# A change to a kernel

A Trainium2 kernel in Tile. Each change is traced through the code before it is run; then its result is given, and at the end why.

## The inputs

From the reference program:

~~~python
kernel_name = 'mk_adj_resnorm_d4_adj_512_b3d574'
~~~

The reference program's inputs, by name, type and shape:

~~~text
x: float32 [3327, 512]
adj: int32 [3327, 3327]
L0_gnn_W: float32 [8, 512, 64]
L0_gnn_a: float32 [8, 128]
L1_gnn_W_nb: float32 [512, 512]
L1_gnn_b_nb: float32 [512]
L1_gnn_W_line: float32 [512, 512]
L1_gnn_b_line: float32 [512]
L2_gnn_W: float32 [512, 512]
L2_gnn_a: float32 [1, 8, 128]
L3_gnn_W: float32 [512, 512]
L3_gnn_a: float32 [256, 1]
~~~

## The kernel

This version passes the check below. Parts that the changes do not touch are left out, as marked.

~~~python
from contextlib import ExitStack
import concourse.bass as bass
import concourse.tile as tile
from concourse import mybir
from concourse._compat import with_exitstack
F32 = mybir.dt.float32
F32R = mybir.dt.float32r
BF = mybir.dt.bfloat16
F8 = mybir.dt.float8e4
I32 = mybir.dt.int32
AF = mybir.ActivationFunctionType
ALU = mybir.AluOpType
AX = mybir.AxisListType
PSUM = bass.MemoryType.PSUM
DRAM = bass.MemoryType.DRAM
P = 128
LN_EPS = 1e-5
ALPHA = 0.2
NEIGHBOURS = 64.0
RCLAMP = 82.0
STEP = float(2 ** 40)
def _row_pieces(n):
    return [(0, n)] if n % 16 == 0 else [(0, n // 16 * 16), (n // 16 * 16, n)]
@with_exitstack
def kernel_body(
    ctx: ExitStack,
    tc: tile.TileContext,
    x: bass.AP,
    adjT: bass.AP,
    w0: bass.AP, w0T: bass.AP, a0: bass.AP,
    wnT: bass.AP, bn: bass.AP, wlT: bass.AP, bl: bass.AP,
    w2: bass.AP, w2T: bass.AP, a2: bass.AP,
    w3: bass.AP, w3T: bass.AP, a3: bass.AP,
    out: bass.AP,
):
    nc = tc.nc
    N, F = x.shape
    NT = (N + P - 1) // P
    NP = NT * P
    LAST = N - (NT - 1) * P
    FC = F // P
    NS = F // P
    HALF = NT // 2
    FW = F // 2
    assert F == 512 and NT % 2 == 0 and N < NP and NT < 32
    IW = HALF * P
    NA = (HALF + 1) // 2
    WA, WB = NA * P, IW - NA * P
    CUTS = ((0, WA // 2), (WA // 2, WA), (WA, WA + WB // 2), (WA + WB // 2, IW))
    assert WA // 2 <= 512
    PIECES = (0, 48, 72, 32)
    EARLY = 10
    QUADS = [(s, min(4, HALF - s)) for s in range(0, HALF, 4)]
    ctx.enter_context(tc.manual_schedule(engines={mybir.EngineType.PE}))
    const = ctx.enter_context(tc.tile_pool(name="const", bufs=1))
    dram = ctx.enter_context(tc.tile_pool(name="dram", bufs=1, space=DRAM))
    qp = ctx.enter_context(tc.tile_pool(name="q", bufs=2, space=PSUM))
    ident = const.tile([P, P], F32, name="ident")
    nc.gpsimd.memset(ident, 0.0)
    nc.gpsimd.affine_select(out=ident, in_=ident, compare_op=ALU.not_equal, fill=1.0, base=0,
                            pattern=[[-1, P]], channel_multiplier=1)
    upto = const.tile([P, P], BF, name="upto")
    nc.gpsimd.memset(upto, 1.0)
    nc.gpsimd.affine_select(out=upto, in_=upto, compare_op=ALU.is_ge, fill=0.0, base=0,
                            pattern=[[1, P]], channel_multiplier=-1)
    below = const.tile([P, P], BF, name="below")
    nc.gpsimd.memset(below, 1.0)
    for g in range(4):
        nc.gpsimd.affine_select(out=below[32 * g:32 * g + 32, :], in_=below[32 * g:32 * g + 32, :],
                                compare_op=ALU.is_gt, fill=0.0, base=0,
                                pattern=[[1, P]], channel_multiplier=-1)
    onecol = const.tile([P, 63], BF, name="onecol")
    nc.gpsimd.memset(onecol, 0.0)
# ... lines 74 to 85 stand in the diff
    nc.vector.tensor_reduce(c1[:, 0, :], iv[:, :, 0:3], AX.X, ALU.add)
    nc.vector.tensor_reduce(c1[:, 1, :], iv[:, :, 3:6], AX.X, ALU.add)
    nc.vector.tensor_scalar(c1[:, 0, :], c1[:, 0, :], 2.0, None, op0=ALU.mult)
    nc.vector.tensor_scalar(c1[:, 1, :], c1[:, 1, :], -2.0, None, op0=ALU.mult)
    nc.vector.tensor_reduce(c1a, c1.rearrange("p o (k s) -> p o s k", s=4), AX.X, ALU.add)
    wa = {li: const.tile([P, FC, 2 * H], F32, name=f"wa{li}") for li, H in ((2, 8), (3, 4))}
    xsum = const.tile([P, FC, NT], F32, name="xsum")
    rec = const.tile([P, NT, 8], F32, name="rec")
    ctd = dram.tile([NT + 1, NP], BF, name="ctd")
    hd = dram.tile([NP, F], F32, name="hd")
    xid = dram.tile([NP, F], F32, name="xid")
    x2 = dram.tile([NP, F], F32, name="x2")
    x3 = dram.tile([NP, F], F32, name="x3")
    md = dram.tile([NP, NP], F8, name="md")
    mask_at = []
    def load_tile(dst, src, t, eng):
        if src.shape[0] == N and t == NT - 1 and LAST < P:
            nc.gpsimd.memset(dst, 0.0)
            for a, z in _row_pieces(LAST):
                eng.dma_start(out=dst[a:z, :], in_=src[t * P + a:t * P + z, :])
        else:
            eng.dma_start(out=dst, in_=src[t * P:(t + 1) * P, :])
    def store_tile(dst, src, t, eng):
        if dst.shape[0] == N and t == NT - 1 and LAST < P:
            for a, z in _row_pieces(LAST):
                eng.dma_start(out=dst[t * P + a:t * P + z, :], in_=src[a:z, :])
        else:
            eng.dma_start(out=dst[t * P:(t + 1) * P, :], in_=src)
    def load_w(pool, src, name, eng=None):
        t = pool.tile([P, FC, src.shape[1]], F32, name=name)
        (eng or nc.scalar).dma_start(out=t, in_=src.rearrange("(c p) m -> p c m", p=P))
        return t
# ... lines 118 to 123 stand in the diff
        mv = pool.tile([P, 4, 2], F32, name="mv")
        rs = pool.tile([P, 4, 2], F32, name="rs")
# ... lines 126 to 133 stand in the diff
                                       op0=ALU.mult, op1=ALU.mult)
        for s, y in enumerate(ys):
            nc.scalar.activation(y, y, AF.Identity, bias=rs[:, s, 1:2], scale=rs[:, s, 0:1])
    def finish_steps(pool, xin, layer, t0, n, hbufs=6, eng=nc.sync, xbufs=None, xpool=None, ebufs=None, pinned=False,
                     together=False):
        H, D = layer.H, layer.D
        ys, xs, steps = [], [], []
        def load():
            for t in range(t0, t0 + n):
                xr = xpool.tile([P, F], F32, name="xr", tag="hb") if xpool else \
                    pool.tile([P, F], F32, name="xr", bufs=xbufs)
                h = pool.tile([P, F], F32, name="h", bufs=hbufs)
                load_tile(h, hd, t, eng)
                ys.append(h)
                load_tile(xr, xin, t, nc.gpsimd)
                xs.append(xr)
        def divide(s):
            h = ys[s]
            ins = nc.vector.tensor_tensor(h.rearrange("p (h d) -> p h d", h=H), h.rearrange("p (h d) -> p h d", h=H),
                                          rec[:, t0 + s, :H].rearrange("p (h e) -> p h e", e=1).to_broadcast([P, H, D]),
                                          op=ALU.mult)
            if pinned and t0 > 2:
                tc.keep_in_program_order(ins)
            if layer.elu:
                e = pool.tile([P, F], F32, name="e", bufs=ebufs)
                ins = nc.scalar.activation(e, h, AF.Exp)
                if pinned and layer.li == 2 and (t0, s) == (2, 0):
                    tc.keep_in_program_order(ins)
                xs.append(e)
        def add(s):
            h, xr = ys[s], xs[s]
            if layer.elu:
                nc.vector.scalar_tensor_tensor(xr, xs[n + s], 1.0, xr, op0=ALU.min, op1=ALU.add)
                nc.vector.scalar_tensor_tensor(h, h, 0.0, xr, op0=ALU.max, op1=ALU.add)
            else:
                nc.vector.tensor_tensor(h, h, xr, op=ALU.add)
        steps.append(load)
        if pinned or together:
            steps += [lambda s=s: divide(s) for s in range(n)] + [lambda s=s: add(s) for s in range(n)]
        else:
            for s in range(n):
                steps += [lambda s=s: divide(s), lambda s=s: add(s)]
        steps.append(lambda: norm_rows(pool, ys, t0))
        return ys, steps
    def finish(*a):
        ys, steps = finish_steps(*a)
        for f in steps:
            f()
        return ys
    class Layer:
        def __init__(self, li, H, elu):
            self.li, self.H, self.D, self.elu = li, H, F // H, elu
            self.HS = H // NS
            self.first_rows = None
            self.vd = dram.tile([NP, F], F32, name=f"v{li}")
            self.rd = dram.tile([H, NP], F32, name=f"r{li}")
        def columns(self, pool):
            H, li = self.H, self.li
            self.dc = pool.tile([P, NT, H], F32, name=f"dc{li}")
        def more_columns(self, pool):
            H, li = self.H, self.li
            self.rc = pool.tile([P, NT, H], F32, name="rc")
            self.qc = pool.tile([P, NT, H], F32, name="qc")
            self.sc = pool.tile([P, NT, H], F32, name="sc")
            self.bi = pool.tile([P, NT, H], F32, name="bi")
        def piece_columns(self, pool):
            HS = self.HS
            self.sden = pool.tile([P, NT, 88 * HS], BF, name="sden")
            nc.gpsimd.memset(self.sden, 0.0)
            self.sm = pool.tile([P, NT, 32 * HS], BF, name="sm")
            nc.gpsimd.memset(self.sm, 0.0)
        def project1(self, pool, ps, xt, t, blocks=False):
            xT = pool.tile([P, FC, P], F32, name="xT")
            if blocks:
                tc.keep_in_program_order(nc.vector.transpose(xT, xt))
            else:
                pt = ps.tile([P, FC, P], F32, name="pt")
                for c in range(FC):
                    nc.tensor.transpose(pt[:, c, :], xt[:, c * P:(c + 1) * P], ident)
                nc.scalar.copy(xT, pt)
            nc.vector.tensor_reduce(xsum[:, :, t], xT, AX.X, ALU.add)
            return xT
        def project2(self, pool, bank, wsb, xT, t):
            H, D = self.H, self.D
# ... lines 218 to 233 left out
        def mean(self, pool, bank, wsb):
            xm = pool.tile([P, FC], F32, name="xm", bufs=1)
            nc.vector.tensor_reduce(xm, xsum, AX.X, ALU.add)
# ... lines 237 to 247 left out
        def prepare_steps(self, pool, half, tag="rr", bufs=2, pinned=False, early=False):
            H = self.H
            ts = slice(half * HALF, (half + 1) * HALF)
            rc, qc, sc, bi = (a[:, ts, :] for a in (self.rc, self.qc, self.sc, self.bi))
            def clamp():
                ins = nc.vector.tensor_scalar(rc, rc, RCLAMP, -RCLAMP, op0=ALU.min, op1=ALU.max)
                if pinned:
                    tc.keep_in_program_order(ins)
# ... lines 256 to 264 left out
            def scales():
                nc.scalar.activation(qc, qc, AF.Exp, scale=1.0 - ALPHA)
                ins = nc.vector.tensor_scalar(sc.bitcast(I32), qc.bitcast(I32), 0x7F800000, None,
                                              op0=ALU.bitwise_and)
                if early:
                    tc.keep_in_program_order(ins)
                nc.vector.reciprocal(sc, sc)
# ... lines 272 to 280 left out
        def cut_steps(self, pool, half, tag="pc", bufs=1, pinned=False, casts=None):
            H, HS = self.H, self.HS
# ... lines 283 to 286 left out
            def chain(c0):
# ... lines 288 to 294 left out
                ins = cast(pc[:, :, :, c0], dc)
                if pinned and not casts:
                    tc.keep_in_program_order(ins)
                ins = nc.vector.tensor_tensor(rest, dc, pc[:, :, :, c0], op=ALU.subtract)
                if pinned and casts:
                    tc.keep_in_program_order(ins)
# ... lines 301 to 330 left out
        def weights(self, tp, yp, j, h, rb, i0, lo=0, w=IW, pinned=False):
            t = tp.tile([P, IW], F32, name="t")
            ins = nc.vector.scalar_tensor_tensor(t[:, :w], rb[:, lo:lo + w], self.qc[:, j, h:h + 1],
                                                 mask_at[0](j, i0 + lo, w), op0=ALU.max, op1=ALU.mult)
            if pinned:
                tc.keep_in_program_order(ins)
            y = yp.tile([P, IW], F8, name="y")
            nc.scalar.activation(y[:, :w], t[:, :w], AF.Sigmoid, bias=self.bi[:, j, h:h + 1],
                                 scale=self.sc[:, j, h:h + 1], saturate=False)
            return t, y
        def unit(self, pools, half, s, background, aside, final=None, ending=None, following=None):
            H, D, HS = self.H, self.D, self.HS
# ... lines 343 to 352 left out
            def den(j0, ys):
                def go(c, j, k, e, lhsT, rhs, w_, last):
# ... lines 355 to 358 left out
                    seen.add((kk, c))
# ... lines 360 to 450 left out
            if not by_pe:
# ... lines 452 to 454 left out
                def blocks(c):
# ... lines 456 to 461 left out
                    for o in range(2):
                        nc.vector.tensor_reduce(red[:, :, o, :], dv[:, :, :, 3 * o:3 * o + 3], AX.X, ALU.add)
# ... lines 464 to 466 left out
                def place(eng=nc.gpsimd):
                    pes = yp.tile([P, HALF, 2, 2, NS], F32, name="pes", tag="y")
                    held.append(pes)
                    for kk in range(4):
                        q0, nq = (0, NA) if kk < 2 else (NA, HALF - NA)
                        src = dd[32 * kk:32 * kk + 32, :4 * nq].rearrange("i (q m) x -> m i q x", m=4)
                        for m in range(4):
                            ins = eng.dma_start(out=pes[32 * m:32 * m + 32, q0:q0 + nq, kk % 2]
                                                .rearrange("p q o s -> p q (o s)"), in_=src[m])
                            if end and kk + m == 0:
                                tc.keep_in_program_order(ins)
                def finish_sums():
                    pes = held[0]
                    if HS == 1:
                        tc.keep_in_program_order(
                            nc.vector.tensor_tensor(pes[:, :, 0], pes[:, :, 0], pes[:, :, 1], op=ALU.add))
                    for k in range(HS):
                        ins = nc.vector.scalar_tensor_tensor(r_[:, :, k, ss], pes[:, :, k, 0, ss], 2.0, r_[:, :, k, ss],
                                                             op0=ALU.mult, op1=ALU.mult)
                        if HS > 1:
                            tc.keep_in_program_order(ins)
                        nc.vector.scalar_tensor_tensor(r_[:, :, k, ss], pes[:, :, k, 1, ss], -2.0, r_[:, :, k, ss],
                                                       op0=ALU.mult, op1=ALU.add)
                    nc.vector.reciprocal(rec[:, t0:t0 + HALF, hs], rec[:, t0:t0 + HALF, hs])
# ... lines 491 to 510 left out
            def reciprocals():
                pv = held[0].rearrange("p t o (k s) -> p t o k s", k=HS)
                for k in range(HS):
                    ins = nc.vector.tensor_tensor(r_[:, :, k, ss], pv[:, :, 0, k, ss], rc[:, :, k, ss], op=ALU.mult)
                    if HS == 2:
                        tc.keep_in_program_order(ins)
                    nc.vector.tensor_tensor(r_[:, :, k, ss], pv[:, :, 1, k, ss], r_[:, :, k, ss], op=ALU.add)
                nc.vector.reciprocal(rec[:, t0:t0 + HALF, hs], rec[:, t0:t0 + HALF, hs])
# ... lines 519 to 587 left out
        def last_jobs(self, e, ob, db, pe, slots):
# ... lines 589 to 594 left out
            def transposed(k):
                if k >= len(quads):
                    return
                q0, n = quads[k]
                pt = qp.tile([P, 4, P], F32, name="pt", tag="q")
                for q in range(n):
                    nc.tensor.transpose(pt[:, q, :], ob[:, (q0 + q) * P:(q0 + q + 1) * P], ident)
                takes.append(slots(q0, n, pt, e))
# ... lines 603 to 608 left out
            def reciprocals():
                pe = held[0]
                nc.vector.tensor_tensor(r_, pe[:, :, 0, s], rc, op=ALU.mult)
                nc.vector.tensor_tensor(r_, pe[:, :, 1, s], r_, op=ALU.add)
                nc.vector.reciprocal(r_, r_)
# ... lines 614 to 623 left out
        def attention(self, rp, extra=None, aside=(), later=None, final=None, slots=None):
            with tc.tile_pool(name="at_t", bufs=3 * self.HS, reuse_waits="tile") as tp, \
                    tc.tile_pool(name="at_y", bufs=7, reuse_waits="tile") as yp, \
                    tc.tile_pool(name="at_v", bufs=3, reuse_waits="tile") as vp, \
                    tc.tile_pool(name="at_s", bufs=2, reuse_waits="tile") as sp, \
                    tc.tile_pool(name="at_po", bufs=1, space=PSUM, reuse_waits="tile") as po_p:
# ... lines 630 to 663 left out
    def unit8(self, pools, n, ring, background, aside, ending=None):
# ... lines 665 to 679 left out
        def den(j, y):
            def go(c, k, e, lhsT, rhs, w_, last):
# ... lines 682 to 684 left out
                seen.add((kk, c))
# ... lines 686 to 697 left out
        def weights(j, t, y, k):
# ... lines 699 to 703 left out
            nc.scalar.activation(yo, to, AF.Sigmoid, bias=self.bi[:, j, h:h + 1],
# ... lines 705 to 766 left out
        if not end:
# ... lines 768 to 778 left out
            def reciprocals():
# ... lines 780 to 785 left out
                if u.wide:
                    tmp = sp.tile([P, HALF, 2, NS - 1], F32, name="tmp", tag="hb")
                    tc.keep_in_program_order(
                        nc.vector.tensor_tensor(tmp, pv[:, 0, :, :, slots], self.sm0[:, :, :, u.parity, slots], op=ALU.add))
# ... lines 790 to 795 left out
                for k in range(2):
# ... lines 797 to 799 left out
                    nc.vector.tensor_tensor(r_[:, k], src[:, :, 1, :], r_[:, k], op=ALU.add)
                nc.vector.reciprocal(r_, r_)
            return jobs[:2] + [sums] + jobs[2:4] + [nothing, reciprocals] + jobs[4:]
        for c in range(2):
            ins = nc.vector.transpose(db[:64, c * (WA // 2):(c + 1) * (WA // 2)], pd[c][:64, :WA // 2])
            if c == 0:
                tc.keep_in_program_order(ins)
# ... lines 807 to 809 left out
        for o in range(2):
            nc.vector.tensor_reduce(red[:, :, o, :], dv[:, :, :, 3 * o:3 * o + 3], AX.X, ALU.add)
# ... lines 812 to 814 left out
        def place(pool):
            pes = pool.tile([P, HALF, 2, 2, NS], F32, name="pes", tag="pes", bufs=1)
            held.append(pes)
            for kk in range(4):
                q0, nq = (0, NA) if kk < 2 else (NA, HALF - NA)
                src = dd[32 * kk:32 * kk + 32, :4 * nq].rearrange("i (q m) x -> m i q x", m=4)
                for m in range(4):
                    ins = nc.sync.dma_start(out=pes[32 * m:32 * m + 32, q0:q0 + nq, kk % 2]
                                            .rearrange("p q o s -> p q (o s)"), in_=src[m])
                    if kk + m == 0:
                        tc.keep_in_program_order(ins)
        for k in range(2):
            nc.vector.tensor_copy(by_head(rec, k), by_head(self.rc, k))
        def finish_sums():
            pes = held[0]
            for k in range(2):
                r_ = by_head(rec, k)
                ab = [pes[:, :, k, o, slots] for o in range(2)]
                for o in range(2):
                    tc.keep_in_program_order(nc.vector.scalar_tensor_tensor(
                        ab[o], ab[o], (2.0, -2.0)[o], self.sm1[:, :, o, k:k + 1], op0=ALU.mult, op1=ALU.add))
                nc.vector.tensor_tensor(r_, ab[0], r_, op=ALU.mult)
                nc.vector.tensor_tensor(r_, ab[1], r_, op=ALU.add)
                nc.vector.reciprocal(r_, r_)
        self.late = [place, lambda pool: finish_sums()]
        return jobs
    def attention8(self, ring, extra, aside, ending):
        with tc.tile_pool(name="at_t", bufs=3, reuse_waits="tile") as tp, \
                tc.tile_pool(name="at_y", bufs=3, reuse_waits="tile") as yp, \
                tc.tile_pool(name="at_v", bufs=3, reuse_waits="tile") as vp, \
                tc.tile_pool(name="at_s", bufs=2, reuse_waits="tile") as sp, \
                tc.tile_pool(name="at_po", bufs=1, space=PSUM, reuse_waits="tile") as po_p:
# ... lines 847 to 864 left out
    def mask_set(raw, t, q, QW, on_act=False):
# ... lines 866 to 869 left out
        if on_act:
            return nc.scalar.activation(dst, raw[:n, :w_], AF.Sigmoid, bias=below0[:n], scale=400.0, saturate=False)
        return nc.vector.tensor_scalar(dst, raw[:n, :w_], 0.0, None, op0=ALU.is_gt, saturate=False)
    def mask_steps(pool, pieces, lag, on_act, pinned, ahead=0):
        held = []
        def step(k):
            if k < len(pieces):
                held.append(mask_load(pool, *pieces[k], nc.scalar if k < ahead else nc.sync))
            if k >= lag:
                ins = mask_set(held[k - lag], *pieces[k - lag], on_act=(k - lag) in on_act)
                if pinned:
                    tc.keep_in_program_order(ins)
# ... lines 882 to 907 left out
    class MaskTiles:
# ... lines 909 to 919 left out
        def load(self, j, half, eng=nc.sync):
            hs = slice(half * IW, (half + 1) * IW)
            ins = eng.dma_start(out=self.tiles[j][:, hs], in_=md[j * P:(j + 1) * P, hs])
            if eng is nc.sync:
                tc.keep_in_program_order(ins)
# ... lines 925 to 927 left out
    def sage(first, first_pool, xin, prev, nxt, wsrc, dst, ring):
# ... lines 929 to 933 left out
        with tc.tile_pool(name="sg_z", bufs=1, reuse_waits="tile") as zp, \
                tc.tile_pool(name="sg_k", bufs=1, reuse_waits="tile") as kpa, \
                tc.tile_pool(name="sg_m", bufs=2, reuse_waits="tile") as mbp, \
                tc.tile_pool(name="sg_c", bufs=3, reuse_waits="tile") as cyp:
# ... lines 938 to 985 left out
            with tc.tile_pool(name="sa_w", bufs=1, reuse_waits="tile") as wp, \
                    tc.tile_pool(name="sa", bufs=2, reuse_waits="tile") as fp, \
                    tc.tile_pool(name="sa_t", bufs=2, reuse_waits="tile") as sp, \
                    tc.tile_pool(name="sa_ps", bufs=2, space=PSUM, reuse_waits="tile") as ps:
# ... lines 990 to 1000 left out
                def step2(xt, xT, t):
# ... lines 1002 to 1010 left out
                    nc.vector.tensor_tensor(xi, pi, blb, op=ALU.add)
                    nc.vector.scalar_tensor_tensor(xi, xi, 0.01, xi, op0=ALU.mult, op1=ALU.max)
                    nc.vector.tensor_tensor(xi, xi, xt, op=ALU.add)
# ... lines 1014 to 1019 left out
                for t0 in range(0, NT, 2):
# ... lines 1021 to 1023 left out
                    if t0 == 8:
# ... lines 1025 to 1030 left out
                        nc.vector.reciprocal(cnt[:, 1, :], cnt[:, 0, :])
# ... lines 1032 to 1056 left out
            with tc.tile_pool(name="sb_w", bufs=1, reuse_waits="tile") as wp, \
                    tc.tile_pool(name="sb_k", bufs=1, reuse_waits="tile") as kpb, \
                    tc.tile_pool(name="sb", bufs=1, reuse_waits="tile") as sp, \
                    tc.tile_pool(name="sb_ps", bufs=1, space=PSUM, reuse_waits="tile") as ps, \
                    tc.tile_pool(name="sb_pk", bufs=1, space=PSUM, reuse_waits="tile") as pkp:
# ... lines 1062 to 1072 left out
                def output(acc, t):
# ... lines 1074 to 1076 left out
                    nc.vector.scalar_tensor_tensor(y, acc, cnt[:, 1, t:t + 1], bnb, op0=ALU.mult, op1=ALU.add)
                    nc.vector.scalar_tensor_tensor(y, y, 0.01, y, op0=ALU.mult, op1=ALU.max)
                    nc.vector.scalar_tensor_tensor(y, y, cnt[:, 2, t:t + 1], xi, op0=ALU.mult, op1=ALU.add)
# ... lines 1080 to 1125 left out
    def third(first):
        with tc.tile_pool(name="col3", bufs=1) as cp:
# ... lines 1128 to 1132 left out
            with tc.tile_pool(name="p_w", bufs=1, reuse_waits="tile") as wp, \
                    tc.tile_pool(name="p", bufs=3, reuse_waits="tile") as pp, \
                    tc.tile_pool(name="p_f", bufs=2, reuse_waits="tile") as fp, \
                    tc.tile_pool(name="p_ps", bufs=2, space=PSUM, reuse_waits="tile") as ps:
# ... lines 1137 to 1159 left out
                        xT = L3.project1(pp, ps, y, t)
                        if s == 0 and groups:
                            ahead, steps = groups.pop(0)
                            for f in steps:
                                f()
                        if pend:
                            L3.project2(pp, bank, wsb, *pend)
                        pend = (xT, t)
                        if t == HALF + 1:
                            L3.prepare(pp, 0)
                            L3.first_rows = L3.rows(rp, 0, 0)
                            L3.cut(pp, 0, "pc", 1, False, True)
                    if t0 == 0:
                        L3.project2(pp, bank, wsb, *pend)
                        pend = None
                L3.project2(pp, bank, wsb, *pend)
                L3.mean(pp, bank, wsb)
            with tc.tile_pool(name="f3", bufs=2) as fp, tc.tile_pool(name="f4", bufs=1) as gp:
                g = gp.tile([P, HALF, F], F32, name="g")
                st = gp.tile([P, HALF, 2, 6], F32, name="st4")
                mv = gp.tile([P, HALF, 2], F32, name="mv4")
                rs = gp.tile([P, HALF, 2], F32, name="rs4")
                FB = F - P
                none = lambda: None
                def store(y, t, k):
                    store_tile(out, y, t, (nc.sync, nc.gpsimd)[k % 2])
                def later(s):
                    jobs = []
                    if s == 0:
                        jobs += [none] * 12
                        for t0 in range(0, HALF, 2):
                            ys, steps = finish_steps(fp, x3, L3, t0, min(2, HALF - t0), 2, together=True)
                            def stores(ys=ys, t0=t0):
                                for q, y in enumerate(ys):
                                    store_tile(out, y, t0 + q, nc.sync)
                            jobs += steps + [stores]
                    elif s == 1:
                        jobs.append(lambda: nc.gpsimd.dma_start(
                            out=g[:, :, 2 * P:], in_=x3[HALF * P:, 2 * P:].rearrange("(q p) f -> p q f", p=P)))
                    elif s == 2:
                        jobs += [none] * 4
                        for q0 in range(0, HALF, 2):
                            jobs += first_slots(q0, min(2, HALF - q0))
                    else:
                        jobs += [none] * 12
                        jobs += [lambda q=q: nc.vector.bn_stats(out=st[:, q, 0, :], in_=g[:, q, :FB])
                                 for q in range(HALF)]
                    return jobs
                def first_slots(q0, n):
                    y = g[:, q0:q0 + n, :2 * P]
                    xe = []
                    def divide():
                        xr = fp.tile([P, 2, 2 * P], F32, name="xr")
                        nc.gpsimd.dma_start(out=xr[:, :n], in_=x3[(HALF + q0) * P:(HALF + q0 + n) * P, :2 * P]
                                            .rearrange("(q p) f -> p q f", p=P))
                        for q in range(q0, q0 + n):
                            yq = g[:, q, :2 * P].rearrange("p (h d) -> p h d", d=P)
                            nc.vector.tensor_tensor(yq, yq, rec[:, HALF + q, :2].rearrange("p (h e) -> p h e", e=1)
                                                    .to_broadcast([P, 2, P]), op=ALU.mult)
                        e = fp.tile([P, 2, 2 * P], F32, name="e")
                        nc.scalar.activation(e[:, :n], y, AF.Exp)
                        xe.extend((xr, e))
                    def add():
                        xr, e = xe
                        nc.vector.scalar_tensor_tensor(xr[:, :n], e[:, :n], 1.0, xr[:, :n], op0=ALU.min, op1=ALU.add)
                        nc.vector.scalar_tensor_tensor(y, y, 0.0, xr[:, :n], op0=ALU.max, op1=ALU.add)
                    return [divide, add]
                def final(s, q0, n, pt):
                    qs = slice(q0, q0 + n)
                    if s < 2:
                        nc.vector.tensor_copy(g[:, qs, s * P:(s + 1) * P], pt[:, :n])
                        return
                    y = g[:, qs, s * P:(s + 1) * P]
                    h = fp.tile([P, 4, P], F32, name="h", bufs=2)
                    nc.vector.tensor_tensor(h[:, :n], pt[:, :n], rec[:, HALF + q0:HALF + q0 + n, s:s + 1]
                                            .to_broadcast([P, n, P]), op=ALU.mult)
                    e = fp.tile([P, 4, P], F32, name="e")
                    nc.scalar.activation(e[:, :n], h[:, :n], AF.Exp)
                    nc.vector.scalar_tensor_tensor(y, e[:, :n], 1.0, y, op0=ALU.min, op1=ALU.add)
                    nc.vector.scalar_tensor_tensor(y, h[:, :n], 0.0, y, op0=ALU.max, op1=ALU.add)
# ... lines 1240 to 1246 stand in the diff
                        y = g[:, q, :]
                        if q % every == 1:
                            keep(nc.scalar.activation(y, y, AF.Identity, bias=rs[:, q, 1:2], scale=rs[:, q, 0:1]))
                        else:
                            keep(nc.vector.tensor_scalar(y, y, rs[:, q, 0:1], rs[:, q, 1:2], op0=ALU.mult, op1=ALU.add))
                        store(y, HALF + q, q)
                    return [factors] + [lambda q=q: one(q) for q in range(q0, q0 + n)]
                def slots(q0, n, pt, e):
# ... lines 1255 to 1261 stand in the diff
                    ex = fp.tile([P, 4, P], F32, name="e")
                    def divide():
                        keep(nc.vector.tensor_tensor(h[:, :n], pt[:, :n], rec[:, HALF + q0:HALF + q0 + n, NS - 1:NS]
                                                     .to_broadcast([P, n, P]), op=ALU.mult))
                    def exp():
                        keep(nc.scalar.activation(ex[:, :n], h[:, :n], AF.Exp))
                    def add1():
                        keep(nc.vector.scalar_tensor_tensor(y, ex[:, :n], 1.0, y, op0=ALU.min, op1=ALU.add))
                    def add2():
                        keep(nc.vector.scalar_tensor_tensor(y, h[:, :n], 0.0, y, op0=ALU.max, op1=ALU.add))
                    def stats(q):
                        keep(nc.vector.bn_stats(out=st[:, q, 1, :], in_=g[:, q, FB:]))
                        keep(nc.vector.bn_aggr(out=mv[:, q, :], in_=st[:, q, :, :]))
                    parts = [divide, exp, add1, add2] + [lambda q=q: stats(q) for q in range(q0, q0 + n)]
                    if e == 1:
                        lasts.append((q0, n, parts))
                    return parts
                lasts = []
                L3.attention(rp, lambda pool, half, s: [lambda: L3.prepare(fp, 1, "xr", 2), lambda: L3.cut(fp, 1, "e", 2)]
                             if (half, s) == (0, 0) else [], later=later, final=final, slots=slots)
                keep = tc.keep_in_program_order
                for _, _, parts in lasts:
                    parts[1]()
# ... lines 1285 to 1291 stand in the diff
                for f in scale(*lasts[-1][:2], keep, 2):
                    f()
                sums.close()
    L0, L2, L3 = Layer(0, 8, False), Layer(2, 8, True), Layer(3, 4, True)
    for layer, a in ((L0, xsum), (L2, wa[2])):
        layer.sm1 = a.rearrange("p c x -> p (c x)")[:, :4 * HALF].rearrange("p (t o k) -> p t o k", o=2, k=2)
    fin0 = ExitStack()
    f0 = fin0.enter_context(tc.tile_pool(name="fin0", bufs=1, side="right"))
    with tc.tile_pool(name="mask0", bufs=1, reuse_waits="tile") as mp0, \
            tc.tile_pool(name="col0", bufs=1) as cp, \
            tc.tile_pool(name="at_r0", bufs=1, reuse_waits="tile") as rp:
        ring = [(rp, "rba")]
        mask0 = mp0.tile([P, NT, NP], F8, name="mask")
        mask_at.append(lambda j, i, w_: mask0[:, j, i:i + w_])
        L0.columns(cp)
        L0.more_columns(cp)
        L0.piece_columns(cp)
        with tc.tile_pool(name="p_w", bufs=1, reuse_waits="tile") as wp, \
                tc.tile_pool(name="p", bufs=3, reuse_waits="tile") as pp, \
                tc.tile_pool(name="p_r", bufs=8, reuse_waits="tile") as rw0, \
                tc.tile_pool(name="p_ps", bufs=2, space=PSUM, reuse_waits="tile") as ps:
            if LAST < P:
                nc.gpsimd.memset(mask0[:, NT - 1, :], 0.0)
            nc.gpsimd.memset(mask0[:, :, N:NP], 0.0)
            pieces = [(t, q, IW // 2) for t in range(NT) for q in range(2)] + \
                [(t, q, IW // 2) for t in range(EARLY) for q in range(2, 4)]
            msteps = mask_steps(rw0, pieces, 5, (), False, 8)
            def load(t):
                xt = pp.tile([P, F], F32, name="xt", bufs=5)
                load_tile(xt, x, t, nc.sync if t < 3 else nc.gpsimd)
                return xt
            def attend(pool, tag, dst, wT, a, k, held):
                H = a.shape[1] // 2
                wt = pool.tile([P, F], F32, name="wt", tag=tag, bufs=FC if tag == "wt" else 2)
                nc.scalar.dma_start(out=wt, in_=wT[k * P:(k + 1) * P, :])
                if k == 0:
                    held["a"] = pool.tile([P, FC, 2 * H], F32, name=f"asb{H}", bufs=1)
                    nc.scalar.dma_start(out=held["a"], in_=a.rearrange("(c p) m -> p c m", p=P))
                    held["p"] = qp.tile([P, FC, 2 * H], F32, name="pa", tag="q")
                for c in range(FC):
                    nc.tensor.matmul(held["p"][:, c, :], wt[:, c * P:(c + 1) * P], held["a"][:, k, :],
                                     start=k == 0 and c == 0, stop=k == FC - 1,
                                     skip_group_check=True)
                if k == FC - 1:
                    nc.vector.tensor_copy(dst, held["p"] if len(dst.shape) == 3 else
                                          held["p"].rearrange("p c (e h) -> p c e h", e=2))
            def bank(e):
                return ps.tile([P, 512], F32, name=f"pw{e}")
            xT = L0.project1(pp, ps, load(0), 0)
            held = {}
            wsb = wp.tile([P, FC, 2, FW + L0.H], F32, name="wsb")
            for k in range(FC):
                attend(pp, "wt", wsb[:, :, :, FW:], w0T, a0, k, held)
            load_wide(wsb, w0, nc.scalar)
            pend = (xT, 0)
            for t in range(1, NT):
                xT = L0.project1(pp, ps, load(t), t)
                L0.project2(pp, bank, wsb, *pend)
                pend = (xT, t)
                for _ in range(2 + (t % 3 == 1) if t < NT - 4 else 7):
                    if msteps:
                        msteps.pop(0)()
                if t == HALF + 1:
                    L0.prepare(pp, 0)
                    L0.cut(pp, 0)
                if t == NT - 6:
                    L0.first_rows = L0.wide_rows(ring, UNITS[0])
            L0.project2(pp, bank, wsb, *pend)
            for f in msteps:
                f()
            L0.mean(pp, bank, wsb)
        def first_jobs(pool, n):
            if n == 0:
                parts, cuts = L0.prepare_steps(f0, 1, "h", 2, True, True), L0.cut_steps(f0, 1, "h", 2, True, False)
                return [lambda: None] * 2 + parts[:1] + cuts + count_jobs(pool, 0) + parts[1:]
            if n == 1:
                return count_jobs(pool, 1)
            if n == 2:
                jobs = []
                for li, wT, a in ((2, w2T, a2), (3, w3T, a3)):
# ... lines 1372 to 1391 left out
    with tc.tile_pool(name="col2", bufs=1) as cp:
# ... lines 1393 to 1396 left out
        with tc.tile_pool(name="fin2", bufs=1, side="right") as f2:
# ... lines 1398 to 1400 left out
            with tc.tile_pool(name="at_r2", bufs=1, reuse_waits="tile") as rp, \
                    tc.tile_pool(name="more2", bufs=1, reuse_waits="tile") as mp:
# ... lines 1403 to 1440 left out
def kernel(**inputs):
# ... lines 1442 to 1445 left out
    for name, a in _layout(inputs).items():
        arrays[f"in_{name}_dram"] = a
        args.append(nc.dram_tensor(f"in_{name}_dram", a.shape, mybir.dt.from_np(a.dtype),
                                   kind="ExternalInput").ap())
    n, f = arrays["in_x_dram"].shape
# ... lines 1451 to 1455 left out
~~~

## The check

Each version is built for the chip and then run in the instruction-level simulator with its race detector on. The run must end, and the outputs must be finite and agree with the reference within bounds. A version can fail by a data race, a semaphore race, a deadlock, NaN or inf, wrong values, a read of memory that it has not written, or a refusal by the build. The simulator fills memory that was never written with NaN and refuses most reads of bytes that still belong to an earlier tile. Tile gives a tile its slot at its first write; tiles of one tag take their slots in the order in which the code first writes them, while other ready work may be reordered; a deadlock over slots is found when the kernel is built.

## Change 1, to the kernel above

~~~diff
--- before.py
+++ after.py
@@ -74,12 +74,12 @@
     nc.gpsimd.memset(onecol[:, 31:32], 1.0)
     below0 = const.tile([P, 1], F32, name="below0")
     nc.gpsimd.memset(below0, -200.0)
-    eps = const.tile([P, 1], F32, name="eps")
-    nc.gpsimd.memset(eps, LN_EPS)
     valid = const.tile([P, 1], F32, name="valid")
     nc.gpsimd.memset(valid, 1.0)
     nc.gpsimd.affine_select(out=valid, in_=valid, compare_op=ALU.is_gt, fill=0.0, base=LAST,
                             pattern=[[0, 1]], channel_multiplier=-1)
+    power = const.tile([P, 8], F32, name="power")
+    nc.gpsimd.memset(power, -0.5)
     c1 = const.tile([P, 2, 16], F32, name="c1")
     c1a = const.tile([P, 2, 4], F32, name="c1a")
     iv = ident.rearrange("p (x c) -> p x c", c=8)
@@ -118,6 +118,10 @@
     def load_wide(t, src, eng):
         for e in range(2):
             eng.dma_start(out=t[:, :, e, :FW], in_=src[:, e * FW:(e + 1) * FW].rearrange("(c p) m -> p c m", p=P))
+    def rsqrt(out, var):
+        n = out.shape[-1]
+        return [nc.gpsimd.tensor_scalar(out, var, LN_EPS, None, op0=ALU.add),
+                nc.gpsimd.tensor_tensor(out, out, power[:, :n], op=ALU.pow)]
     def norm_rows(pool, ys, t0):
         n = len(ys)
         st = pool.tile([P, 4, 6], F32, name="st")
@@ -126,8 +130,7 @@
         for s, y in enumerate(ys):
             nc.vector.bn_stats(out=st[:, s, :], in_=y)
             nc.vector.bn_aggr(out=mv[:, s, :], in_=st[:, s, :])
-        nc.scalar.activation(rs[:, :n, 0], mv[:, :n, 1], AF.Sqrt, bias=eps)
-        nc.vector.reciprocal(rs[:, :n, 0], rs[:, :n, 0])
+        rsqrt(rs[:, :n, 0], mv[:, :n, 1])
         if t0 + n == NT:
             nc.vector.tensor_tensor(rs[:, n - 1, 0:1], rs[:, n - 1, 0:1], valid, op=ALU.mult)
         nc.vector.scalar_tensor_tensor(rs[:, :n, 1], mv[:, :n, 0], -1.0, rs[:, :n, 0],
@@ -1240,7 +1243,6 @@
                 def scale(q0, n, keep, every):
                     def factors():
                         qs = slice(q0, q0 + n)
-                        keep(nc.vector.reciprocal(rs[:, qs, 0], rs[:, qs, 0]))
                         keep(nc.vector.scalar_tensor_tensor(rs[:, qs, 1], mv[:, qs, 0], -1.0, rs[:, qs, 0],
                                                             op0=ALU.mult, op1=ALU.mult))
                     def one(q):
@@ -1255,7 +1257,7 @@
                     keep = tc.keep_in_program_order if e == 1 else lambda ins: ins
                     qs = slice(q0, q0 + n)
                     if e == 2:
-                        return [lambda: nc.scalar.activation(rs[:, qs, 0], mv[:, qs, 1], AF.Sqrt, bias=eps)] + \
+                        return [lambda: rsqrt(rs[:, qs, 0], mv[:, qs, 1])] + \
                             scale(q0, n, keep, 3)
                     y = g[:, qs, (NS - 1) * P:]
                     h = fp.tile([P, 4, P], F32, name="h", bufs=2)
@@ -1285,7 +1287,8 @@
                 for k, (q0, n, parts) in enumerate(lasts):
                     for f in parts[2:]:
                         f()
-                    keep(nc.scalar.activation(rs[:, q0:q0 + n, 0], mv[:, q0:q0 + n, 1], AF.Sqrt, bias=eps))
+                    for ins in rsqrt(rs[:, q0:q0 + n, 0], mv[:, q0:q0 + n, 1]):
+                        keep(ins)
                     if k > 0:
                         for f in scale(*lasts[k - 1][:2], keep, 2):
                             f()
~~~

### Trace

1. The hunks in order.
 - Constants: `eps` [P,1] F32 goes. `power` [P,8] F32 arrives in `const` (bufs=1), memset to -0.5 on GpSimd.
 - New helper `rsqrt(out, var)`: a GpSimd add of `LN_EPS`, then a GpSimd `pow` by `power[:, :n]`. It returns a list of two instructions.
 - `norm_rows`: the ScalarE Sqrt and VectorE reciprocal on `rs[:, :n, 0]` become `rsqrt`.
 - `scale.factors`: the reciprocal of `rs[:, qs, 0]` goes.
 - `slots`, `e == 2`: the Sqrt lambda becomes an `rsqrt` lambda.
 - Loop over `lasts`: the kept Sqrt becomes two kept `rsqrt` instructions.
 - No PSUM bank, pool tag or hand-written semaphore is touched.

2. Space. `eps` was 4 bytes per partition and `power` is 32. The growth is at most 28 bytes, and none if a tile is padded to 32 bytes per partition. The growth is small, so no total is needed.

3. Who writes `power` before its first read? `nc.gpsimd.memset(power, -0.5)` covers all eight columns of all 128 partitions, in the setup section before any layer. `rsqrt` is a closure defined after it in the same function, so the name resolves. The tile lives in `const`, which is entered on `ctx` and stays open to the end. Its slot cannot pass to another tile. Closed.

4. Shapes in `rsqrt`. `n = out.shape[-1]`.
 - In `norm_rows` the output is `rs[:, :n, 0]` on a tile `[P, 4, 2]`. The integer index drops the last dimension, leaving [P,n] with element step 2, so `out.shape[-1]` is n and not 2. The removed `reciprocal` used this same two-dimensional view.
 - `var` is `mv[:, :n, 1]`, also [P,n] with step 2, and `power[:, :n]` is [P,n] with step 1.
 - The tile holds four rows, so n ≤ 4.
 - In the third layer the view is `rs[:, qs, 0]` of `[P, HALF, 2]`, with n at most 7. HALF ≤ 15, because `NT < 32` and NT is even.
 - For the `e == 2` job qs = 0:7. For the first quad of `lasts` it is 7:11. The last one may have n from 1 to 4.
 Eight columns of `power` suffice each time, so no access leaves the tile.

5. Are the operands legal for GpSimd? The Trainium skill, in its PSUM page, says GpSimd cannot touch PSUM. `rs`, `mv` and `power` come from `pool` or `gp` and `const`. `gp` is `tc.tile_pool(name="f4", bufs=1)` with the default SBUF space, and `const` likewise. The pool that `finish_steps` passes to `norm_rows` also supplies `h`, which `load_tile` fills by DMA, and DMA cannot reach PSUM, so that pool is SBUF. All operands are F32, start at partition 0 and span 128 partitions.

6. Is `pow` accepted on this engine in a tensor-tensor form? The Trainium skill does not say. The printed code contains no earlier `ALU.pow`. The exponent is held in a tile, so the add and the power are separate instructions and no immediate exponent is asked of `tensor_scalar`. Nothing printed contradicts the operation, but nothing printed proves it. This stays an open risk of a build refusal.

7. Arithmetic. The old chain gave 1/sqrt(1.0*var + 1e-5). The new one gives (var + 1e-5)^(-0.5), which is the same quantity. With var = 0, as on a constant row, the result is 1e-5^(-0.5) ≈ 316.2, finite. For a padded last tile, `rs[:, n - 1, 0:1]` is still multiplied by `valid` after the helper. The base is positive for any non-negative variance, so no NaN arises from a negative base.

8. Is a reciprocal now applied twice or never? In `norm_rows` both old lines go. `factors` lost its reciprocal, so each of its callers must supply a finished inverse root.
 - Caller one is `[lambda: rsqrt(...)] + scale(q0, n, keep, 3)` for `e == 2`, where the helper job precedes `factors`.
 - Caller two is `scale(*lasts[k - 1][:2], keep, 2)`. At k = 0 `rsqrt` runs on quad 0 and nothing is scaled. At k = 1 `rsqrt` runs on quad 1 and quad 0 is scaled.
 - Caller three, `scale(*lasts[-1][:2], keep, 2)`, comes after the loop, whose last trip has already finished that quad.
 No quad is scaled with a raw root, and none is inverted twice.

9. Are the variances written first? For `e == 2` the old Sqrt stood at the same place and read the same `mv[:, qs, 1]`. The internals of `last_jobs` that place the job are left out. In `lasts`, `parts[2:]` runs `add1`, `add2`, then `stats(q)` for every q of the quad, ending in `bn_aggr(out=mv[:, q, :], ...)`. That writes both mean and variance before `rsqrt` is traced. Closed by `for f in parts[2:]`.

10. Ordering between and around the two new instructions. `pow` reads the `out` that the add wrote. The Trainium skill's GPSIMD page warns that consecutive Pool instructions are no barrier between Q7 cores when one reads partitions that a different core wrote. Here both instructions use partitions 0–127 lane for lane, so core k reads only what core k wrote. Read-after-write inside one core's pipeline is a separate matter, and it is covered because Tile records the tile access and emits the semaphores it needs. The edges VectorE `bn_aggr` → GpSimd add, and GpSimd pow → VectorE `scalar_tensor_tensor` or `valid` multiply, are tracked tile accesses as well. `pow` with `out` equal to its first input is elementwise at identical addresses, so no element is overwritten before it is read.

11. Could the added GpSimd work close a wait cycle? In `norm_rows` as `finish_steps` calls it, the add waits for `bn_aggr`, which waits for `h` and `xr`. Their loads, including `load_tile(xr, xin, t, nc.gpsimd)`, are created earlier. A later `xr` load may wait for a slot released by older readers, and those readers do not need that later load. In the tail, the kept order is stats (VectorE), add and pow (GpSimd), `factors` and `one` (VectorE or ScalarE), then `store`, partly on GpSimd. `rsqrt` for quad k precedes the stores of quad k-1 in the GpSimd order, but it depends on the statistics of quad k only. Those columns of `g` are disjoint in q from quad k-1, and the statistics were traced before that scaling. Every edge points forward in program order, so no cycle forms.

12. Does `keep` accept the new return value? In the tail, `for ins in rsqrt(...)` passes the two instructions singly. In the `e == 2` job the lambda returns a list. Other printed jobs return None, as `divide` does, or an instruction, as the `bn_stats` lambda in `later` does. The printed callers, such as `for f in steps: f()` and `parts[1]()`, drop the value. The code that runs the `e == 2` job is left out.

13. Any remaining use of `eps`? The three printed uses are all replaced. Left-out regions cannot be searched, and they do not decide the forecast.

14. Weighing. Shapes, initialisation, formula, call pairing and dependencies all close. The riskiest new access is the in-place `pow` reading `out` and `power[:, :n]`. Its bytes are provided by `nc.gpsimd.memset(power, -0.5)` and the preceding add, ordered by Tile's tracking. The remaining doubt is whether the build accepts `pow` on GpSimd, which would show as a refusal. The forecast is a pass.

Verdict before the run: it passes the check (chance of passing: 82 in 100).

### Result

The version deadlocked.

~~~text
DeadlockException: Deadlock detected!
  line 1455, in kernel: with tile.TileContext(nc) as tc:
~~~

## Trying a fix

The message reports a deadlock on leaving `tile.TileContext` at line 1455; it names no instruction. In the tail, `rsqrt` builds its whole list before the loop reaches `keep(ins)`. Both the add and the `pow` are therefore traced when the add is pinned. At every other printed place an instruction is pinned before the next one of its engine is traced. The likely cycle is that pinning the add late puts it behind the GpSimd work already traced, which includes `pow`, while `pow` reads the add's `out`. The line that sets it off is `for ins in rsqrt(...)`. A repair can pin each instruction as soon as it is traced. Passing `keep` into the helper does so and retains both pins; the two other callers pin nothing and stay as they are.

~~~diff
--- before.py
+++ after.py
@@ -119,8 +119,8 @@
         for e in range(2):
             eng.dma_start(out=t[:, :, e, :FW], in_=src[:, e * FW:(e + 1) * FW].rearrange("(c p) m -> p c m", p=P))
-    def rsqrt(out, var):
+    def rsqrt(out, var, keep=lambda ins: ins):
         n = out.shape[-1]
-        return [nc.gpsimd.tensor_scalar(out, var, LN_EPS, None, op0=ALU.add),
-                nc.gpsimd.tensor_tensor(out, out, power[:, :n], op=ALU.pow)]
+        keep(nc.gpsimd.tensor_scalar(out, var, LN_EPS, None, op0=ALU.add))
+        keep(nc.gpsimd.tensor_tensor(out, out, power[:, :n], op=ALU.pow))
     def norm_rows(pool, ys, t0):
         n = len(ys)
@@ -1288,6 +1288,5 @@
                     for f in parts[2:]:
                         f()
-                    for ins in rsqrt(rs[:, q0:q0 + n, 0], mv[:, q0:q0 + n, 1]):
-                        keep(ins)
+                    rsqrt(rs[:, q0:q0 + n, 0], mv[:, q0:q0 + n, 1], keep)
                     if k > 0:
                         for f in scale(*lasts[k - 1][:2], keep, 2):
~~~

With each pin set straight after its instruction, the add precedes `pow` in both the data order and the pinned order, so that cycle is gone. No tile, byte or arithmetic changes. The risk is that the deadlock comes from GpSimd work elsewhere, such as `norm_rows` beside loads on the same queue, since the message names no instruction. A refusal of `pow` could also have been hidden. A pass is somewhat more likely than not. Chance of passing: 62 in 100.

The patched version passed the check.

The run confirms that `pow` is accepted on GpSimd and that pinning each instruction as it is traced removes the deadlock; the patched version was not run on a chip. The patch cures the fault for the check, keeps both pins and gives up nothing. The edge that a late pin adds remains inferred, because neither the message nor the run shows it. No other printed place pins late.

## Why change 1 failed

The rule that decides the case is that `tc.keep_in_program_order` has to be called on an instruction before the next one of its engine is traced, when that next one depends on it. It is borne out by the runs: the failing and the patched version pin the same add and the same `pow`, on the same engine and with the same operands, and differ only in when the pins are set and in that `rsqrt` no longer returns a list. `norm_rows` drops that value; the code that runs the `e == 2` lambda is left out, so that it drops the value too is assumed. A pin on GpSimd is therefore not the fault in itself, nor are the unpinned loads and stores beside it.

How a late pin closes a cycle is inferred, since the body of `keep_in_program_order` is not printed.

Before the change the place was protected by its form. `keep(nc.scalar.activation(...))` creates one instruction and pins it in the same expression, so nothing of its engine could be traced in between. The change replaced that one call with a helper that returns two finished instructions.

On a chip. The build stops while the instructions are being ordered, so no program exists and nothing reaches a chip.

The trace in hindsight. Step 11 went wrong. It closed with "Every edge points forward in program order, so no cycle forms", a claim that holds for data edges and for pins set at once. It did not ask when the pins of the add and `pow` are set. It also ended "the kept order" with `store`, although `store(y, HALF + q, q)` is not passed to `keep`.

Step 12 noticed that `for ins in rsqrt(...)` passes the instructions singly, but asked only whether `keep` accepts the values, not what had been traced by then. Step 14 then ranked a refusal of `pow` as the remaining doubt. The patched version, which keeps `pow`, shows that the build accepts it.

The printed warning was the diff itself: `keep(nc.scalar.activation(...))` became a loop of `keep(ins)` over a finished list. The other printed pins are set at once, as in `keep(nc.vector.bn_stats(...))` followed by `keep(nc.vector.bn_aggr(...))`. That contrast could justify strong suspicion, though not a proven cycle.

To carry over. When a change puts an instruction under `tc.keep_in_program_order`, check that it is pinned before the next one of its engine is traced. A helper that returns a finished list of one engine's instructions for its caller to pin sets every pin but the last late, and forward data edges alone do not exclude a deadlock.
